# A change to a kernel

A Trainium2 kernel in raw Bass. Each change is traced through the code before it is run; then its result is given, and at the end why.

## The inputs

From the reference program:

~~~python
kernel_name = 'mk_xattn_ffn_d1_seqx_r2_a49de9'
~~~

The reference program's inputs, by name, type and shape:

~~~text
x: float32 [2, 2048, 512]
ctx_768: float32 [2, 77, 384]
L0_xattn_Wq: float32 [512, 512]
L0_xattn_Wk: float32 [384, 512]
L0_xattn_Wv: float32 [384, 512]
L0_xattn_Wo: float32 [512, 512]
L0_xattn_bo: float32 [512]
L0_ffn_gate_w: float32 [8, 512]
L0_ffn_w1: float32 [8, 512, 2048]
L0_ffn_w2: float32 [8, 2048, 512]
~~~

## The kernel

This version passes the check below. Parts that the changes do not touch are left out, as marked.

~~~python
import concourse.bass as bass
from concourse import mybir
from concourse.alu_op_type import AluOpType as ALU
from contextlib import ExitStack
F32 = mybir.dt.float32
F32R = mybir.dt.float32r
BF16 = mybir.dt.bfloat16
U32 = mybir.dt.uint32
ACT = mybir.ActivationFunctionType
AX = mybir.AxisListType
P = 128
B, S, D = 2, 2048, 512
H, HD = 8, 64
J, CK = 77, 384
E, F = 8, 2048
CAP = 2 * S // E
KD, KC, KF = D // P, CK // P, F // P
HJ = H * J
HALF = HJ // 2
MAIN, REST = 6 * J, 2 * J
PAIR = 2 * J
CH = [(c * P, min(P, HJ - c * P)) for c in range(-(-HJ // P))]
NCH = len(CH)
WC = NCH * P
TPB = 2
NT = S // P
NBLK = B * NT // TPB
COLS = B * E
CT = CAP // P
EPS = 1e-5
CAND = 3
ROUNDS = 15
NV = 5
def xattn_expert_choice(nc, x, ctx, wq, wk, wv, wo, bo, gate_w, w1, w2, out):
    xn2_rows = nc.dram_tensor("xn2_rows", (B * S, D), F32, kind="Internal").ap()
# ... lines 36 to 39 left out
    top = ExitStack()
    with top:
        def sb(scope, name, shape, dt=F32):
            return scope.enter_context(nc.sbuf_tensor(name, shape, dt))
        def sem(name):
            return top.enter_context(nc.semaphore(name))
        ident = sb(top, "ident", [P, P])
        ones_bf = sb(top, "ones_bf", [P, P], BF16)
        before_bf = sb(top, "before_bf", [P, P], BF16)
        col_iota = sb(top, "col_iota", [P, P], BF16)
        quarter_iota = sb(top, "quarter_iota", [P, CT], BF16)
        part_iota = sb(top, "part_iota", [P, 1], BF16)
# ... lines 52 to 57 stand in the diff
        tok_idx = sb(top, "tok_idx", [P, COLS, CT], U32)
        tok_gate = sb(top, "tok_gate", [P, COLS, CT])
        XB = sb(top, "XB", [P, 2, TPB, D])
        rows_in = XB[:].rearrange("p b t d -> p (b t) d")
        assert 2 * TPB == CT
        ps = top.enter_context(nc.psum_tensor("ps", [P, 8, 512], F32))
# ... lines 64 to 69 left out
        cnt = sb(top, "cnt", [P, E * CAND], BF16)
# ... lines 71 to 98 left out
        BH = sb(attn, "BH", [P, B, NCH, D], F32R)
        BL = sb(attn, "BL", [P, B, NCH, D], F32R)
# ... lines 101 to 114 left out
        c_const = sem("c_const")
# ... lines 116 to 126 left out
        def fold_bufs(n):
            kind, b, c = folds[n]
            pair = ps[:, 2 * (n % 4):2 * (n % 4) + 2, :]
            if kind == "A":
                src = pair[:, :, 0:HALF]
                hi, lo = (t[:, b, c, :].rearrange("p (h j) -> p h j", h=2) for t in (AH, AL))
            else:
                src = pair[:, 0, :]
                hi, lo = BH[:, b, c, :], BL[:, b, c, :]
            return src, hi, lo
        with nc.Block() as block:
            @block.sync
            def _(sp):
# ... lines 140 to 145 left out
                for t in range(TPB):
                    sp.dma_start(bo_rows[:, t, :], bo.partition_broadcast(P)).then_inc(d_bo, 16)
                sp.wait_ge(d_bo, 16 * TPB)
            @block.gpsimd
            def _(pool):
# ... lines 151 to 155 left out
                pool.wait_ge(c_zero, 2)
                pool.affine_select(out=before_bf[:], in_=before_f[:], compare_op=ALU.is_gt, fill=0.0, base=0,
                                   pattern=[[1, P]], channel_multiplier=-1).then_inc(c_const, 1)
# ... lines 159 to 164 stand in the diff
                          allow_small_or_imprecise_dtypes=True).then_inc(c_const, 1)
                pool.iota(part_iota[:], pattern=[[0, 1]], base=0, channel_multiplier=1,
                          allow_small_or_imprecise_dtypes=True).then_inc(c_const, 1)
                pool.iota(tile_iota[:], pattern=[[NT, B], [0, E], [1, NT]], base=0, channel_multiplier=0,
                          allow_small_or_imprecise_dtypes=True).then_inc(c_const, 1)
            @block.tensor
            def _(pe):
# ... lines 172 to 193 left out
                for t in range(KD):
                    bank = (0, 1, 6, 7)[t]
# ... lines 196 to 218 left out
            def _(act):
                for n in range(len(folds)):
                    act.wait_ge(p_fold, n + 1)
                    src, hi, _ = fold_bufs(n)
                    nc.scalar.activation(hi, src, ACT.Copy).then_inc(e_hi, 1)
            @block.vector
            def _(dve):
# ... lines 226 to 232 left out
                for m, (dst, step, bank) in enumerate(((kx, 0, 2), (vx, PAIR, 4))):
                    dve.wait_ge(p_kv, m + 1)
                    for t in range(KD):
                        for h in range(2):
                            at = step * t + h * J
# ... lines 238 to 246 left out
                for n in range(len(folds)):
                    dve.wait_ge(e_hi, n + 1)
                    src, hi, lo = fold_bufs(n)
                    nc.vector.tensor_tensor(lo, src, hi.bitcast(F32), ALU.subtract).then_inc(e_lo, 1)
        init.close()
        tiles = ExitStack()
        XR = sb(tiles, "XR", [P, 2, TPB, D])
        XN = sb(tiles, "XN", [P, TPB, D])
        xTh = sb(tiles, "xTh", [P, TPB, D], F32R)
        xTl = sb(tiles, "xTl", [P, TPB, D], F32R)
        PR = sb(tiles, "PR", [P, TPB, H, J])
        pTh = sb(tiles, "pTh", [P, TPB, NCH, P], F32R)
        pTl = sb(tiles, "pTl", [P, TPB, NCH, P], F32R)
        X1 = sb(tiles, "X1", [P, 2, TPB, D])
        XN2 = sb(tiles, "XN2", [P, 2, TPB, D])
        xn2T = sb(tiles, "xn2T", [P, TPB, D])
        st1 = sb(tiles, "st1", [P, TPB, 6])
        mv1 = sb(tiles, "mv1", [P, TPB, 2])
        rs1 = sb(tiles, "rs1", [P, TPB])
        ve1 = sb(tiles, "ve1", [P, TPB])
        st2 = sb(tiles, "st2", [P, TPB, 6])
# ... lines 268 to 273 stand in the diff
        gmax = sb(tiles, "gmax", [P, TPB])
        gexp = sb(tiles, "gexp", [P, TPB, E])
        gsub = sb(tiles, "gsub", [P, TPB, E])
        gsum = sb(tiles, "gsum", [P, TPB])
        grec = sb(tiles, "grec", [P, TPB])
        d_x = [sem(f"d_x{i}") for i in range(2)]
# ... lines 280 to 290 stand in the diff
        def steps(eng, body):
            for i in range(FIRST, LOOP[0]):
                body(i, i % 2, i // 2, lambda n: 0 <= n < NBLK)
            with eng.Fori(LOOP[0] // 2, LOOP[1] // 2, 1) as k:
                for u in range(2):
# ... lines 296 to 316 stand in the diff
            if not isinstance(i, int):
                return None
            k = (i - GATED) * SLOTS + slot - (SLOTS - 1)
            return k if 0 <= k < ROUNDS else None
# ... lines 321 to 327 stand in the diff
            ins.then_inc(s_link, 1)
            nc.vector.wait_ge(s_link, chained[0])
        def u32(t):
            return t[:].bitcast(U32)
        def spread(t):
            return t[:].unsqueeze(2).broadcast_to([P, E, NT])
        def each_cand(t):
# ... lines 335 to 341 stand in the diff
            dve.wait_ge(s_kept, n)
            nc.vector.tensor_reduce(best[:], kept[:], AX.X, ALU.max).then_inc(s_best, 1)
            dve.wait_ge(s_best, n)
            nc.vector.tensor_tensor(thr[:], thr[:], best[:], ALU.max).then_inc(s_thr, 1)
        def dve_round(dve, b, k):
            n = b * ROUNDS + k + 1
            if k == 0:
                dve.wait_ge(v_gate, (b + 1) * (NBLK // B))
# ... lines 350 to 364 left out
            nc.vector.tensor_tensor(hit[:], probs[:, b].unsqueeze(2).broadcast_to(shape),
                                    cand[:].unsqueeze(3).broadcast_to(shape), ALU.is_ge).then_inc(s_hit, 1)
            nc.vector.tensor_scalar(u32(bits), u32(bits), 2, None, ALU.logical_shift_right).then_inc(s_bits, 1)
            dve.wait_ge(s_hit, n)
            with nc.allow_low_precision(reason="counts up to 16 are exact in bfloat16"):
                nc.vector.tensor_reduce(cnt[:], hit[:].rearrange("p e m t -> p (e m) t"), AX.X,
# ... lines 371 to 377 stand in the diff
            nc.vector.tensor_tensor(tied[:], probs[:, b], spread(thr), ALU.is_equal)
            link(nc.vector.tensor_tensor(above[:], probs[:, b], spread(thr), ALU.is_gt))
            with nc.allow_low_precision(reason="counts up to 16 are exact in bfloat16"):
                nc.vector.tensor_reduce(cnt[:, 0:E], above[:], AX.X, ALU.add).then_inc(s_mask, 1)
        def pe_before(pe, b, m):
            pe.wait_ge(s_mask, 2 * b + m + 1)
            inside, sums, counts, _ = choice(BANK[b])
            if m == 0:
                nc.tensor.matmul(counts[:, 0:E], ones_bf[:], cnt[:, 0:E], start=True, stop=True)
            flat = (tied, chosen)[m][:].rearrange("p c t -> p (c t)")
            nc.tensor.matmul(inside, before_bf[:], flat, start=True, stop=True)
            nc.tensor.matmul(sums, ones_bf[:], flat, start=True, stop=True).then_inc(s_before, 1)
        def dve_places(dve, b, m):
            dve.wait_ge(s_before, 2 * b + m + 1)
            inside, sums, _, _ = choice(BANK[b])
            link(nc.vector.tensor_tensor_scan(run[:].rearrange("p c t -> p (c t)"),
                                              chain[:].rearrange("p c t -> p (c t)"), sums, 0.0, ALU.mult, ALU.add))
            link(nc.vector.tensor_tensor(run2[:], run[:], sums.rearrange("p (c t) -> p c t", t=NT), ALU.subtract))
            nc.vector.tensor_tensor(place[:], run2[:], inside.rearrange("p (c t) -> p c t", t=NT),
                                    ALU.add).then_inc(s_placed, 1)
            dve.wait_ge(s_placed, 2 * b + m + 1)
        def dve_chosen(dve, b):
            dve.wait_ge(s_before, 2 * b + 1)
            nc.vector.tensor_scalar(room[:], choice(BANK[b])[2][:, 0:E], -1.0, float(CAP), ALU.mult, ALU.add)
            dve_places(dve, b, 0)
            link(nc.vector.tensor_tensor(q1[:], place[:], spread(room), ALU.is_lt))
            link(nc.vector.tensor_tensor(q2[:], q1[:], tied[:], ALU.mult))
            nc.vector.tensor_tensor(chosen[:], q2[:], above[:], ALU.add).then_inc(s_mask, 1)
# ... lines 406 to 423 left out
        def dve_vals(b):
            shape = [P, E * NT, CT]
            def each(t):
                return t.unsqueeze(2).broadcast_to(shape)
            link(nc.vector.tensor_tensor(inq[:].rearrange("p c t q -> p (c t) q"),
                                         each(quarter[:].rearrange("p c t -> p (c t)")),
                                         quarter_iota[:].unsqueeze(1).broadcast_to(shape), ALU.is_equal))
            numbers = [part_iota[:].broadcast_to([P, E * NT]), tile_iota[:, b].rearrange("p e t -> p (e t)"),
                       *(g[:].rearrange("p c t -> p (c t)") for g in gp)]
            for v, number in enumerate(numbers):
                last = nc.vector.tensor_tensor(vals[:, b, :, :, v, :].rearrange("p c t q -> p (c t) q"),
                                               inq[:].rearrange("p c t q -> p (c t) q"), each(number), ALU.mult)
            last.then_inc(s_vals, 1)
# ... lines 437 to 440 left out
        def dve_one_hot(c):
            shape = [P, NT, P]
            nc.vector.tensor_tensor(hot[:], rows_flat[:, bass.ds(c * NT, NT)].unsqueeze(2).broadcast_to(shape),
                                    col_iota[:].unsqueeze(1).broadcast_to(shape), ALU.is_equal).then_inc(h_hot, 1)
        def pe_lookup(pe, c, bank):
            pe.wait_ge(h_hot, c + 1)
            for t in range(NT):
                last = nc.tensor.matmul(choice(bank)[3], hot[:, t, :],
                                        vals_flat[:, bass.ds(c * (NT * NV * CT) + t * NV * CT, NV * CT)],
                                        start=(t == 0), stop=(t == NT - 1))
            last.then_inc(h_used, 1)
        def dve_found(dve, c, bank):
            dve.wait_ge(h_used, c + 1)
            nc.vector.tensor_copy(found[:].rearrange("p v q -> p (v q)"), choice(bank)[3]).then_inc(h_found, 1)
            dve.wait_ge(h_found, c + 1)
            nc.vector.tensor_tensor(fsum[:], found[:, 2, :], found[:, 3, :], ALU.add).then_inc(h_fsum, 1)
            nc.vector.scalar_tensor_tensor(out=flat_idx[:, bass.ds(c * CT, CT)], in0=found[:, 1, :], scalar=float(P),
                                           in1=found[:, 0, :], op0=ALU.mult, op1=ALU.add)
            dve.wait_ge(h_fsum, c + 1)
            nc.vector.tensor_tensor(flat_gate[:, bass.ds(c * CT, CT)], fsum[:], found[:, 4, :],
                                    ALU.add).then_inc(h_idx, 1)
# ... lines 462 to 474 left out
        def sp_weights(sp, i, e, g, wait):
# ... lines 476 to 478 left out
            sp.dma_start(w1_raw[:, g % 2], a).then_inc(f_raw[g % 2], 16)
            sp.dma_start(w2_raw[:, g % 2], b).then_inc(f_raw[g % 2], 16)
        def sp_attention(sp):
            def step(i, u, half, has):
# ... lines 483 to 489 left out
                for kind, n in lanes:
                    if kind == "x":
# ... lines 492 to 498 stand in the diff
                        free = sp.snap(n - 1)
                        if early(i, n, 2):
                            sp.wait_ge(v_x1, free)
                        sp.dma_start(XR[:, 1 - u], src).then_inc(d_xr[1 - u], 16)
                    else:
# ... lines 504 to 510 stand in the diff
            def early(i, n, k):
                return n >= k if isinstance(n, int) else True
            for n in range(2):
                sp.dma_start(XB[:, n], x_blk[n]).then_inc(d_x[n], 16)
# ... lines 515 to 519 left out
            for i in range(NBLK - 4, LAST + 1):
                step(i, i % 2, i // 2, lambda n: 0 <= n < NBLK)
                if i == NBLK - 4:
# ... lines 523 to 547 stand in the diff
            nc.scalar.activation(gexp[:], gsub[:], ACT.Exp).then_inc(a_gexp, 1)
# ... lines 549 to 569 stand in the diff
        def stats(src, st, done):
            for t in range(TPB):
                last = nc.vector.bn_stats(st[:, t, :], src[:, t, :])
            last.then_inc(done, 1)
# ... lines 574 to 584 stand in the diff
            nc.vector.tensor_reduce(gmax[:], scores, AX.X, ALU.max).then_inc(v_gmax, 1)
            dve.wait_ge(v_gmax, n + 1)
            nc.vector.tensor_tensor(gsub[:], scores, gmax[:].unsqueeze(2).broadcast_to([P, TPB, E]),
                                    ALU.subtract).then_inc(v_gsub, 1)
        def dve_gate(dve, n):
            dve.wait_ge(a_gexp, n + 1)
            nc.vector.tensor_reduce(gsum[:], gexp[:], AX.X, ALU.add).then_inc(v_gsum, 1)
            dve.wait_ge(v_gsum, n + 1)
            nc.vector.reciprocal(grec[:], gsum[:]).then_inc(v_grec, 1)
            dve.wait_ge(v_grec, n + 1)
            b, pair = n // (NBLK // B), n % (NBLK // B) if isinstance(n, int) else n & (NBLK // B - 1)
            flat = probs[:].rearrange("p b e t -> p (b e t)")
            for t in range(TPB):
                to = b * (E * NT) + pair * TPB + t
# ... lines 599 to 631 stand in the diff
                elif has(i - 2):
# ... lines 633 to 699 stand in the diff
            for t in range(TPB):
                for dk in range(KD):
                    last = nc.tensor.matmul(scores[:, t, :], xn2T[:, t, dk * P:(dk + 1) * P], gwT[:, dk, :],
                                            start=(dk == 0), stop=(dk == KD - 1))
            last.then_inc(p_g, 1)
        def pe_xn2T(u):
            for t in range(TPB):
                for dk in range(KD):
                    last = nc.tensor.transpose(ps[:, 6 + t, dk * P:(dk + 1) * P],
                                               XN2[:, u, t, dk * P:(dk + 1) * P], ident[:])
            last.then_inc(p_xn2T, 1)
        def pe_attention(pe):
            def three(psum, pairs, **kw):
                n = len(pairs)
                for k, (wh, wl, mh, ml) in enumerate(pairs):
                    nc.tensor.matmul(psum, wh, mh, start=(k == 0), stop=False, **kw)
# ... lines 716 to 744 stand in the diff
                        batch = i // (NBLK // B)
                        base = [batch * KD * HJ + dk * HJ for dk in range(KD)]
                    else:
                        base0 = pe.snap(i // (NBLK // B) * (KD * HJ))
# ... lines 749 to 773 stand in the diff
                        for dk in range(KD):
                            last = nc.tensor.transpose(ps[:, 6 + t, dk * P:(dk + 1) * P],
                                                       XN[:, t, dk * P:(dk + 1) * P], ident[:])
                    last.then_inc(p_xT, 1)
                if has(i - 1):
                    pe.wait_ge(v_pTl, i)
                    if has(i - 2):
                        pe.wait_ge(v_x1, i - 1)
                    n = i - 1
                    if isinstance(n, int):
                        batch = n // (NBLK // B)
                        base = [(batch * NCH + c) * D for c in range(NCH)]
                    else:
                        base0 = pe.snap(n // (NBLK // B) * (NCH * D))
                        base = [base0 + c * D for c in range(NCH)]
                    fh, fl = (m[:].rearrange("p b k n -> p (b k n)") for m in (BH, BL))
                    for t in range(TPB):
                        last = three(ps[:, 4 + t, :],
# ... lines 792 to 807 stand in the diff
        ffn = ExitStack()
        SLOTS1, SLOTS2 = 4, 8
# ... lines 810 to 821 left out
        EB = KD * CAP
# ... lines 823 to 838 left out
        def pool_experts(pool):
            def gather(i, first):
                if not first:
                    passed(pool, f_rows, i * CT * 16)
                pool.wait_ge(h_idx, i + 1)
# ... lines 844 to 850 stand in the diff
                    passed(pool, f_tr, i * KD)
                src = xn2_rows[0:S, :] if first else xn2_rows
                for c in range(CT):
                    pool.indirect_dma_start(out=rows_in[:, c, :], out_offset=None, in_=src,
                                            in_offset=bass.IndirectOffsetOnAxis(ap=gidx[:, c:c + 1], axis=0),
                                            ).then_inc(f_rows, 16)
            def body(i, more):
                if more:
                    gather(i + 1, False)
                pool.tensor_copy(sidx[:], flat_idx[:, bass.ds(i * CT, CT)]).then_inc(f_sidx, 1)
# ... lines 861 to 863 left out
                for c in range(CT):
                    pool.indirect_dma_start(out=out_rows,
                                            out_offset=bass.IndirectOffsetOnAxis(ap=sidx[:, c:c + 1], axis=0),
                                            in_=Y[:, c, :], in_offset=None, compute_op=ALU.add,
                                            ).then_inc(f_scat, 16)
# ... lines 869 to 875 stand in the diff
            columns(pool, body)
        def act_experts(act):
            def weights(i, f, wait1, wait2):
# ... lines 879 to 881 left out
                if wait1 is not None:
                    act.wait_ge(f_up, wait1)
                nc.scalar.activation(w1h[:, f % SLOTS1], w1_raw[:, g % 2, :, j * P:(j + 1) * P],
                                     ACT.Copy).then_inc(f_w1h, 1)
                if wait2 is not None:
                    act.wait_ge(f_down, wait2)
                nc.scalar.activation(w2h[:, f % SLOTS2], w2_raw[:, g % 2, j, :], ACT.Copy).then_inc(f_w2h, 1)
            def token_chunk(i, k, bank):
                act.wait_ge(f_tr, i * KD + k + 1)
                half = (i & 1) * EB
                nc.scalar.activation(flat_eTh[:, bass.ds(half + k * CAP, CAP)], ps[:, bank, :],
                                     ACT.Copy).then_inc(f_eTh, 1)
            def body(i, more):
# ... lines 895 to 913 left out
                for c in range(CT // 2, CT):
                    last = nc.scalar.activation(Y[:, c, :], ps[:, c, :], ACT.Copy,
                                                scale=flat_gate[:, bass.ds(i * CT + c, 1)])
                last.then_inc(f_ya, 1)
# ... lines 918 to 923 stand in the diff
        def dve_experts(dve):
            def weights(f, n):
                g, j = divmod(f, GF)
                dve.wait_ge(f_w1h, n + 1)
                nc.vector.tensor_tensor(w1l[:, f % SLOTS1], w1_raw[:, g % 2, :, j * P:(j + 1) * P],
                                        w1h[:, f % SLOTS1].bitcast(F32), ALU.subtract).then_inc(f_w1l, 1)
                dve.wait_ge(f_w2h, n + 1)
                nc.vector.tensor_tensor(w2l[:, f % SLOTS2], w2_raw[:, g % 2, j, :],
                                        w2h[:, f % SLOTS2].bitcast(F32), ALU.subtract).then_inc(f_w2l, 1)
            def token_chunk(i, k, bank):
                dve.wait_ge(f_eTh, i * KD + k + 1)
                at = bass.ds((i & 1) * EB + k * CAP, CAP)
                nc.vector.tensor_tensor(flat_eTl[:, at], ps[:, bank, :], flat_eTh[:, at].bitcast(F32),
                                        ALU.subtract).then_inc(f_eTl, 1)
            def body(i, more):
# ... lines 939 to 976 left out
                for c in range(CT // 2):
                    last = nc.vector.tensor_scalar(Y[:, c, :], ps[:, c, :], flat_gate[:, bass.ds(i * CT + c, 1)],
                                                   None, ALU.mult)
                last.then_inc(f_yd, 1)
# ... lines 981 to 988 stand in the diff
            columns(dve, body)
        def pe_experts(pe):
            def transposes(i, k, bank):
# ... lines 992 to 1026 left out
            def body(i, more):
                halves[0] = (i & 1) * EB if isinstance(i, int) else pe.snap((i & 1) * EB)
                for f in range(KF):
# ... lines 1030 to 1036 stand in the diff
                        pe.wait_ge(a_xn2T, NBLK)
                        pe_gate(gate_sc7)
                    if q is not None and q - 1 in ROUNDS_AT:
# ... lines 1040 to 1097 left out
~~~

## The check

Each version is built for the chip and then run in the instruction-level simulator with its race detector on. The run must end, and the outputs must be finite and agree with the reference within bounds. A version can fail by a data race, a semaphore race, a deadlock, NaN or inf, wrong values, a read of memory that it has not written, or a refusal by the build. The simulator fills memory that was never written with NaN and refuses most reads of bytes that still belong to an earlier tile.

## Change 1, to the kernel above

~~~diff
--- before.py
+++ after.py
@@ -52,6 +52,7 @@
         tile_iota = sb(top, "tile_iota", [P, B, E, NT], BF16)
         eps_c = sb(top, "eps_c", [P, TPB])
         pow_c = sb(top, "pow_c", [P, TPB])
+        minus_c = sb(top, "minus_c", [P, TPB])
         bo_rows = sb(top, "bo_rows", [P, TPB, D])
         gwT = sb(top, "gwT", [P, KD, E])
         probs = sb(top, "probs", [P, B, E, NT])
@@ -159,6 +160,7 @@
                 pool.memset(ones_bf[:], 1.0).then_inc(c_const, 1)
                 pool.memset(eps_c[:], EPS).then_inc(c_const, 1)
                 pool.memset(pow_c[:], -0.5).then_inc(c_const, 1)
+                pool.memset(minus_c[:], -1.0).then_inc(c_const, 1)
                 pool.iota(col_iota[:], pattern=[[1, P]], base=0, channel_multiplier=0,
                           allow_small_or_imprecise_dtypes=True).then_inc(c_const, 1)
                 pool.iota(quarter_iota[:], pattern=[[1, CT]], base=0, channel_multiplier=0,
@@ -268,6 +270,9 @@
         mv2 = sb(tiles, "mv2", [P, TPB, 2])
         rs2 = sb(tiles, "rs2", [P, TPB])
         ve2 = sb(tiles, "ve2", [P, TPB])
+        nb1 = sb(tiles, "nb1", [P, TPB])
+        nb2 = sb(tiles, "nb2", [P, TPB])
+        nmax = sb(tiles, "nmax", [P, TPB, H])
         smax = sb(tiles, "smax", [P, TPB, H])
         ssum = sb(tiles, "ssum", [P, TPB * H])
         srec = sb(tiles, "srec", [P, TPB * H])
@@ -280,11 +285,11 @@
         d_xr = [sem(f"d_xr{i}") for i in range(2)]
         d_x1 = [sem(f"d_x1{i}") for i in range(2)]
         d_xn2 = [sem(f"d_xn2{i}") for i in range(2)]
-        (v_st1, v_mv1, g_ve1, g_rs1, v_xn, p_xT, a_xTh, v_xTl, p_s, v_max, v_sub, a_exp, v_sum, v_rec, g_prob,
-         p_pT, a_pTh, v_pTl, p_o, g_xr, v_x1, v_st2, v_mv2, g_ve2, g_rs2, v_xn2, p_xn2T, a_xn2T, p_g,
-         v_gmax, v_gsub, a_gexp, v_gsum, v_grec, v_gate) = (sem(n) for n in (
-             "v_st1 v_mv1 g_ve1 g_rs1 v_xn p_xT a_xTh v_xTl p_s v_max v_sub a_exp v_sum v_rec g_prob "
-             "p_pT a_pTh v_pTl p_o g_xr v_x1 v_st2 v_mv2 g_ve2 g_rs2 v_xn2 p_xn2T a_xn2T p_g "
+        (v_st1, v_mv1, g_ve1, g_rs1, g_nb1, a_xn, p_xT, a_xTh, v_xTl, p_s, v_max, v_nmax, a_exp, v_rec, g_prob,
+         p_pT, a_tails, v_tails, a_pTh, v_pTl, p_o, g_xr, v_x1, v_st2, v_mv2, g_ve2, g_rs2, g_nb2, a_xn2, p_xn2T,
+         a_xn2T, p_g, v_gmax, v_gsub, a_gexp, v_gsum, v_grec, v_gate) = (sem(n) for n in (
+             "v_st1 v_mv1 g_ve1 g_rs1 g_nb1 a_xn p_xT a_xTh v_xTl p_s v_max v_nmax a_exp v_rec g_prob "
+             "p_pT a_tails v_tails a_pTh v_pTl p_o g_xr v_x1 v_st2 v_mv2 g_ve2 g_rs2 g_nb2 a_xn2 p_xn2T a_xn2T p_g "
              "v_gmax v_gsub a_gexp v_gsum v_grec v_gate").split())
         FIRST, LAST = -2, NBLK
         LOOP = (4, NBLK // B + 2)
@@ -296,21 +301,19 @@
                     body(2 * k + u, u, k, lambda n: True)
             for i in range(LOOP[1], LAST + 1):
                 body(i, i % 2, i // 2, lambda n: 0 <= n < NBLK)
-        def scores(t, part):
-            return (ps[:, 2 * t, 0:MAIN], ps[:, 1, t * REST:(t + 1) * REST])[part]
-        SCORES = (ps[:, 0:4:2, 0:MAIN].rearrange("p t (h j) -> p t h j", j=J),
-                  ps[:, 1, 0:TPB * REST].rearrange("p (t h j) -> p t h j", t=TPB, j=J))
-        HEADS = ((0, MAIN // J), (MAIN // J, H))
+        def tile_scores(t):
+            return ps[:, 2 * t:2 * t + 2, 0:HALF].rearrange("p s (h j) -> p s h j", j=J)
         TAIL = CH[-1][1]
-        tails = ps[0:TAIL, 3, 0:TPB * P].rearrange("p (t q) -> p t q", q=P)
-        gate_sc, gate_sc7 = (ps[:, bank, 0:TPB * E].rearrange("p (t e) -> p t e", e=E) for bank in (3, 7))
+        tails = ps[0:TAIL, 1:3, HALF:HALF + P]
+        gate_sc = ps[:, 3, HALF:HALF + TPB * E].rearrange("p (t e) -> p t e", e=E)
+        gate_sc7 = ps[:, 7, 0:TPB * E].rearrange("p (t e) -> p t e", e=E)
         (s_init, s_bits, s_cand, s_hit, s_cnt, s_tot, s_kept, s_best, s_thr, s_link, s_mask, s_before, s_placed, s_vals, h_hot,
          h_used, h_found, h_fsum, h_idx) = (sem(n) for n in (
              "s_init s_bits s_cand s_hit s_cnt s_tot s_kept s_best s_thr s_link s_mask s_before s_placed s_vals h_hot "
              "h_used h_found h_fsum h_idx").split())
-        SLOTS = 4
+        SLOTS = 3
         GATED = NBLK // B + 2
-        CHOICE = GATED + (ROUNDS + 1) // SLOTS
+        CHOICE = GATED + ROUNDS // SLOTS
         def at(i, n):
             return isinstance(i, int) and i == n
         def round_at(i, slot):
@@ -321,7 +324,9 @@
         def choice(bank):
             inside, sums = ps[:, bank, 128:128 + E * NT], ps[:, bank, 256:256 + E * NT]
             return inside, sums, ps[:, bank, 384:384 + E * CAND], ps[:, bank, 416:416 + NV * CT]
-        BANK = (3, 7)
+        BANK = (0, 7)
+        def round_bank(b, k):
+            return BANK[1] if b == 1 else 0 if k % SLOTS == 0 else 3
         chained = [0]
         def link(ins):
             chained[0] += 1
@@ -335,7 +340,7 @@
             return t.unsqueeze(2).broadcast_to([P, E, CAND])
         def dve_narrow(dve, b, k):
             n = b * ROUNDS + k + 1
-            counts = choice(BANK[b])[2].rearrange("p (e m) -> p e m", m=CAND)
+            counts = choice(round_bank(b, k))[2].rearrange("p (e m) -> p e m", m=CAND)
             dve.wait_ge(s_tot, n)
             nc.vector.scalar_tensor_tensor(out=kept[:], in0=counts, scalar=float(CAP), in1=cand[:],
                                            op0=ALU.is_ge, op1=ALU.mult).then_inc(s_kept, 1)
@@ -371,7 +376,7 @@
                                         ALU.add).then_inc(s_cnt, 1)
         def pe_round(pe, b, k):
             pe.wait_ge(s_cnt, b * ROUNDS + k + 1)
-            nc.tensor.matmul(choice(BANK[b])[2], ones_bf[:], cnt[:], start=True, stop=True).then_inc(s_tot, 1)
+            nc.tensor.matmul(choice(round_bank(b, k))[2], ones_bf[:], cnt[:], start=True, stop=True).then_inc(s_tot, 1)
         def dve_masks(dve, b):
             dve_narrow(dve, b, ROUNDS - 1)
             dve.wait_ge(s_thr, (b + 1) * ROUNDS)
@@ -492,7 +497,7 @@
                         src = x_blk[n]
                         free = sp.snap(n - 1)
                         if early(i, n, 2):
-                            sp.wait_ge(v_xn, free)
+                            sp.wait_ge(a_xn, free)
                         sp.dma_start(XB[:, u], src).then_inc(d_x[u], 16)
                     elif kind == "xr":
                         src = x_blk[n]
@@ -504,7 +509,7 @@
                         to1, to2, done = out_blk[n], xn2_blk[n], sp.snap(n + 1)
                         sp.wait_ge(v_x1, done)
                         sp.dma_start(to1, X1[:, u]).then_inc(d_x1[u], 16)
-                        sp.wait_ge(v_xn2, done)
+                        sp.wait_ge(a_xn2, done)
                         sp.dma_start(to2, XN2[:, u]).then_inc(d_xn2[u], 16)
             def has_(has, n):
                 return has(n) if isinstance(n, int) else True
@@ -523,25 +528,30 @@
                     for g in range(2):
                         sp_weights(sp, 0, 0, g, False)
             step(LAST + 1, (LAST + 1) % 2, (LAST + 1) // 2, lambda n: 0 <= n < NBLK)
-        def pool_rstd(pool, mv, ve, rs, ready, mid, done, n):
+        def pool_rstd(pool, mv, ve, rs, nb, ready, mid, scaled, done, used, n):
             pool.wait_ge(ready, n + 1)
+            if not isinstance(n, int) or n > 0:
+                pool.wait_ge(used, n)
+            pool.tensor_tensor(nb[:], mv[:, :, 0], minus_c[:], ALU.mult)
             pool.tensor_tensor(ve[:], mv[:, :, 1], eps_c[:], ALU.add).then_inc(mid, 1)
             pool.wait_ge(mid, n + 1)
-            pool.tensor_tensor(rs[:], ve[:], pow_c[:], ALU.pow).then_inc(done, 1)
+            pool.tensor_tensor(rs[:], ve[:], pow_c[:], ALU.pow).then_inc(scaled, 1)
+            pool.wait_ge(scaled, n + 1)
+            pool.tensor_tensor(nb[:], nb[:], rs[:], ALU.mult).then_inc(done, 1)
         def pool_attention(pool):
             def step(i, u, half, has):
                 if has(i - 1):
                     pool.wait_ge(d_xr[1 - u], 16 * half + 16 * u)
                     pool.tensor_tensor(XR[:, 1 - u], XR[:, 1 - u], bo_rows[:], ALU.add).then_inc(g_xr, 1)
                 if has(i - 2):
-                    pool_rstd(pool, mv2, ve2, rs2, v_mv2, g_ve2, g_rs2, i - 2)
+                    pool_rstd(pool, mv2, ve2, rs2, nb2, v_mv2, g_ve2, g_rs2, g_nb2, a_xn2, i - 2)
                 if has(i + 2):
-                    pool_rstd(pool, mv1, ve1, rs1, v_mv1, g_ve1, g_rs1, i + 2)
+                    pool_rstd(pool, mv1, ve1, rs1, nb1, v_mv1, g_ve1, g_rs1, g_nb1, a_xn, i + 2)
                 if has(i):
-                    pool.wait_ge(v_rec, i + 1)
-                    p = PR[:].rearrange("p t h j -> p (t h) j")
-                    pool.tensor_tensor(p, p, srec[:].unsqueeze(2).broadcast_to([P, TPB * H, J]),
-                                       ALU.mult).then_inc(g_prob, 1)
+                    for t in range(TPB):
+                        pool.wait_ge(v_rec, 2 * i + t + 1)
+                        over = srec[:, t * H:(t + 1) * H].unsqueeze(2).broadcast_to([P, H, J])
+                        pool.tensor_tensor(PR[:, t], PR[:, t], over, ALU.mult).then_inc(g_prob, 1)
             steps(pool, step)
         def act_gate_exp(act, n):
             act.wait_ge(v_gsub, n + 1)
@@ -549,21 +559,42 @@
         def act_xn2T(act, n):
             act.wait_ge(p_xn2T, n + 1)
             nc.scalar.activation(xn2T[:], ps[:, 6:8, :], ACT.Copy).then_inc(a_xn2T, 1)
+        def act_normalise(act, src, rs, nb, dst, ready, done, n):
+            act.wait_ge(ready, n + 1)
+            for t in range(TPB):
+                last = nc.scalar.activation(dst[:, t, :], src[:, t, :], ACT.Identity, bias=nb[:, t:t + 1],
+                                            scale=rs[:, t:t + 1])
+            last.then_inc(done, 1)
         def act_attention(act):
+            def exp(i, t):
+                act.wait_ge(v_nmax, 2 * i + t + 1)
+                for h in range(H):
+                    last = nc.scalar.activation(PR[:, t, h, :], tile_scores(t)[:, h // 4, h % 4, :], ACT.Exp,
+                                                bias=nmax[:, t, h:h + 1], scale=HD ** -0.5,
+                                                accum_out=ssum[:, t * H + h:t * H + h + 1])
+                last.then_inc(a_exp, 1)
             def step(i, u, half, has):
                 if has(i - 1):
                     act.wait_ge(p_pT, i)
+                    nc.scalar.activation(pTh[0:TAIL, :, NCH - 1, :], tails, ACT.Copy).then_inc(a_tails, 1)
                     nc.scalar.activation(pTh[:, :, 0:NCH - 1, :],
-                                         ps[:, 6:8, :].rearrange("p t (c q) -> p t c q", q=P), ACT.Copy)
-                    nc.scalar.activation(pTh[0:TAIL, :, NCH - 1, :], tails, ACT.Copy).then_inc(a_pTh, 1)
+                                         ps[:, 6:8, :].rearrange("p t (c q) -> p t c q", q=P),
+                                         ACT.Copy).then_inc(a_pTh, 1)
+                if has(i - 3):
+                    act_gate_exp(act, i - 3)
+                if has(i - 2):
+                    if not isinstance(i, int) or i >= 4:
+                        act.wait_ge(d_xn2[u], 16 * half - 16)
+                    act_normalise(act, X1[:, u], rs2, nb2, XN2[:, u], g_nb2, a_xn2, i - 2)
+                if has(i):
+                    exp(i, 0)
                 if has(i + 1):
                     act.wait_ge(p_xT, i + 2)
                     nc.scalar.activation(xTh[:], ps[:, 6:8, :], ACT.Copy).then_inc(a_xTh, 1)
                 if has(i):
-                    act.wait_ge(v_sub, i + 1)
-                    nc.scalar.activation(PR[:], PR[:], ACT.Exp, scale=HD ** -0.5).then_inc(a_exp, 1)
-                if has(i - 3):
-                    act_gate_exp(act, i - 3)
+                    exp(i, 1)
+                if has(i + 2):
+                    act_normalise(act, XB[:, u], rs1, nb1, XN, g_nb1, a_xn, i + 2)
                 if has(i - 2):
                     act_xn2T(act, i - 2)
             steps(act, step)
@@ -574,11 +605,6 @@
         def aggregate(st, mv, done):
             for t in range(TPB):
                 last = nc.vector.bn_aggr(mv[:, t, :], st[:, t, :])
-            last.then_inc(done, 1)
-        def normalise(src, mv, rs, dst, done):
-            for t in range(TPB):
-                last = nc.vector.tensor_scalar(dst[:, t, :], src[:, t, :], mv[:, t, 0:1], rs[:, t:t + 1],
-                                               ALU.subtract, ALU.mult)
             last.then_inc(done, 1)
         def dve_gate_scores(dve, n, scores):
             dve.wait_ge(p_g, n + 1)
@@ -599,33 +625,44 @@
                 last = nc.vector.tensor_scalar(flat[:, bass.ds(to, E, step=NT)], gexp[:, t, :],
                                                grec[:, t:t + 1], None, ALU.mult)
             last.then_inc(v_gate, 1)
+        def dve_x1(dve, n, u, stored):
+            dve.wait_ge(p_o, n + 1)
+            dve.wait_ge(g_xr, n + 1)
+            if stored is not None:
+                dve.wait_ge(d_x1[u], stored)
+            nc.vector.tensor_tensor(X1[:, u], ps[:, 4:6, :], XR[:, u], ALU.add).then_inc(v_x1, 1)
+            dve.wait_ge(v_x1, n + 1)
+            stats(X1[:, u], st2, v_st2)
         def dve_attention(dve):
             def step(i, u, half, has):
+                if round_at(i, 0) is not None:
+                    dve_round(dve, 0, round_at(i, 0))
+                if at(i, CHOICE + 1):
+                    dve_chosen(dve, 0)
                 if has(i - 1):
+                    dve.wait_ge(a_tails, i)
+                    nc.vector.tensor_tensor(pTl[0:TAIL, :, NCH - 1, :], tails,
+                                            pTh[0:TAIL, :, NCH - 1, :].bitcast(F32),
+                                            ALU.subtract).then_inc(v_tails, 1)
                     dve.wait_ge(a_pTh, i)
                     nc.vector.tensor_tensor(pTl[:, :, 0:NCH - 1, :],
                                             ps[:, 6:8, :].rearrange("p t (c q) -> p t c q", q=P),
-                                            pTh[:, :, 0:NCH - 1, :].bitcast(F32), ALU.subtract)
-                    nc.vector.tensor_tensor(pTl[0:TAIL, :, NCH - 1, :], tails,
-                                            pTh[0:TAIL, :, NCH - 1, :].bitcast(F32),
-                                            ALU.subtract).then_inc(v_pTl, 1)
-                if round_at(i, 0) is not None:
-                    dve_round(dve, 0, round_at(i, 0))
+                                            pTh[:, :, 0:NCH - 1, :].bitcast(F32), ALU.subtract).then_inc(v_pTl, 1)
+                if round_at(i, 1) is not None:
+                    dve_round(dve, 0, round_at(i, 1))
                 if at(i, CHOICE + 1):
+                    dve_places(dve, 0, 1)
                     dve_rows(dve, 0)
-                if at(i, CHOICE + 2):
-                    dve_found(dve, 0, BANK[0])
+                    dve_vals(0)
+                    dve_one_hot(0)
+                if has(i - 3):
+                    dve_gate_scores(dve, i - 3, gate_sc)
                 if has(i - 2):
-                    dve.wait_ge(p_o, i - 1)
-                    dve.wait_ge(g_xr, i - 1)
-                    if not isinstance(i, int) or i >= 4:
-                        dve.wait_ge(d_x1[u], 16 * half - 16)
-                        dve.wait_ge(d_xn2[u], 16 * half - 16)
-                    nc.vector.tensor_tensor(X1[:, u], ps[:, 4:6, :], XR[:, u], ALU.add).then_inc(v_x1, 1)
-                    dve.wait_ge(v_x1, i - 1)
-                    stats(X1[:, u], st2, v_st2)
+                    dve_x1(dve, i - 2, u, 16 * half - 16 if not isinstance(i, int) or i >= 4 else None)
                 if has(i + 2):
                     dve.wait_ge(d_x[u], 16 * half + 32)
+                    if has(i + 1):
+                        dve.wait_ge(g_nb1, i + 2)
                     if has(i - 2):
                         dve.wait_ge(v_st2, i - 1)
                     stats(XB[:, u], st1, v_st1)
@@ -633,67 +670,46 @@
                     dve.wait_ge(v_st2, i - 1)
                 if has(i - 2):
                     aggregate(st2, mv2, v_mv2)
-                if has(i + 2):
-                    dve.wait_ge(v_st1, i + 3)
-                if has(i - 2):
-                    dve.wait_ge(g_rs2, i - 1)
-                    normalise(X1[:, u], mv2, rs2, XN2[:, u], v_xn2)
-                if round_at(i, 1) is not None:
-                    dve_round(dve, 0, round_at(i, 1))
-                if has(i + 2):
-                    aggregate(st1, mv1, v_mv1)
+                if at(i, CHOICE + 1):
+                    dve_found(dve, 0, BANK[0])
                 if has(i):
-                    dve.wait_ge(p_s, i + 1)
-                    for sc, (h0, h1) in zip(SCORES, HEADS):
-                        last = nc.vector.tensor_reduce(smax[:, :, h0:h1], sc, AX.X, ALU.max)
-                    last.then_inc(v_max, 1)
-                    dve.wait_ge(v_max, i + 1)
-                    for sc, (h0, h1) in zip(SCORES, HEADS):
-                        top_of = smax[:, :, h0:h1].unsqueeze(3).broadcast_to([P, TPB, h1 - h0, J])
-                        last = nc.vector.tensor_tensor(PR[:, :, h0:h1, :], sc, top_of, ALU.subtract)
-                    last.then_inc(v_sub, 1)
-                if has(i - 3):
-                    dve_gate_scores(dve, i - 3, gate_sc)
-                if round_at(i, 2) is not None:
-                    dve_round(dve, 0, round_at(i, 2))
-                if at(i, CHOICE):
-                    dve_masks(dve, 0)
+                    for t in range(TPB):
+                        if t == 0 and has(i + 2):
+                            dve.wait_ge(v_st1, i + 3)
+                        dve.wait_ge(p_s, 2 * i + t + 1)
+                        nc.vector.tensor_reduce(smax[:, t, :].rearrange("p (s h) -> p s h", s=2), tile_scores(t),
+                                                AX.X, ALU.max).then_inc(v_max, 1)
+                        if t == 0 and has(i + 2):
+                            aggregate(st1, mv1, v_mv1)
+                        dve.wait_ge(v_max, 2 * i + t + 1)
+                        nc.vector.tensor_scalar(nmax[:, t, :], smax[:, t, :], -HD ** -0.5, None,
+                                                ALU.mult).then_inc(v_nmax, 1)
+                        if t == 0 and has(i - 3):
+                            dve_gate(dve, i - 3)
+                else:
+                    if has(i + 2):
+                        dve.wait_ge(v_st1, i + 3)
+                        aggregate(st1, mv1, v_mv1)
+                    if has(i - 3):
+                        dve_gate(dve, i - 3)
                 if has(i + 1):
                     dve.wait_ge(a_xTh, i + 2)
                     nc.vector.tensor_tensor(xTl[:], ps[:, 6:8, :], xTh[:].bitcast(F32),
                                             ALU.subtract).then_inc(v_xTl, 1)
                 if has(i):
-                    dve.wait_ge(a_exp, i + 1)
-                    nc.vector.tensor_reduce(ssum[:], PR[:].rearrange("p t h j -> p (t h) j"), AX.X,
-                                            ALU.add).then_inc(v_sum, 1)
-                    dve.wait_ge(v_sum, i + 1)
-                    nc.vector.reciprocal(srec[:], ssum[:]).then_inc(v_rec, 1)
-                if has(i + 2):
-                    dve.wait_ge(g_rs1, i + 3)
-                    if has(i + 1):
-                        dve.wait_ge(p_xT, i + 2)
-                    normalise(XB[:, u], mv1, rs1, XN, v_xn)
-                if has(i - 3):
-                    dve_gate(dve, i - 3)
-                if round_at(i, 3) is not None:
-                    dve_round(dve, 0, round_at(i, 3))
+                    for t in range(TPB):
+                        dve.wait_ge(a_exp, 2 * i + t + 1)
+                        nc.vector.reciprocal(srec[:, t * H:(t + 1) * H],
+                                             ssum[:, t * H:(t + 1) * H]).then_inc(v_rec, 1)
+                if round_at(i, 2) is not None:
+                    dve_round(dve, 0, round_at(i, 2))
                 if at(i, GATED + 1):
                     dve_gate_parts(0)
                 if at(i, CHOICE):
-                    dve_chosen(dve, 0)
-                    dve_places(dve, 0, 1)
-                if at(i, CHOICE + 1):
-                    dve_vals(0)
-                    dve_one_hot(0)
+                    dve_masks(dve, 0)
             steps(dve, step)
-            u = (NBLK - 1) % 2
-            dve.wait_ge(p_o, NBLK)
-            dve.wait_ge(g_xr, NBLK)
-            dve.wait_ge(d_x1[u], 16 * (NBLK // 2 - 1))
-            dve.wait_ge(d_xn2[u], 16 * (NBLK // 2 - 1))
-            nc.vector.tensor_tensor(X1[:, u], ps[:, 4:6, :], XR[:, u], ALU.add).then_inc(v_x1, 1)
-            dve.wait_ge(v_x1, NBLK)
-            stats(X1[:, u], st2, v_st2)
+            dve_x1(dve, NBLK - 1, (NBLK - 1) % 2, 16 * (NBLK // 2 - 1))
+            dve.wait_ge(g_nb2, NBLK - 1)
             dve.wait_ge(v_st2, NBLK)
             aggregate(st2, mv2, v_mv2)
         def pe_gate(scores):
@@ -716,29 +732,37 @@
                     nc.tensor.matmul(psum, wh, ml, start=False, stop=False, **kw)
                     last = nc.tensor.matmul(psum, wl, mh, start=False, stop=(k == n - 1), **kw)
                 return last
+            def second_norm(i, u, has):
+                pe.wait_ge(a_xn2, i - 1)
+                if has(i + 1):
+                    pe.wait_ge(v_xTl, i + 2)
+                pe_xn2T(u)
             def step(i, u, half, has):
-                if round_at(i - 1, 3) is not None:
-                    pe_round(pe, 0, round_at(i - 1, 3))
+                if round_at(i - 1, 2) is not None:
+                    pe_round(pe, 0, round_at(i - 1, 2))
                 if at(i, CHOICE + 1):
-                    pe_before(pe, 0, 1)
-                    pe.wait_ge(s_placed, 2)
-                if at(i, CHOICE + 2):
-                    pe.wait_ge(s_vals, 1)
-                    pe_lookup(pe, 0, BANK[0])
+                    pe_before(pe, 0, 0)
                 if has(i - 1):
-                    pe.wait_ge(g_prob, i)
+                    pe.wait_ge(g_prob, 2 * i - 1)
                     if has(i - 3):
                         pe.wait_ge(a_xn2T, i - 2)
                     elif has(i):
                         pe.wait_ge(v_xTl, i + 1)
-                    if has(i - 4):
-                        pe.wait_ge(v_gsub, i - 3)
                     flat = PR[:].rearrange("p t h j -> p (t h j)")
                     for t in range(TPB):
+                        if t:
+                            pe.wait_ge(g_prob, 2 * i)
                         for c, (c0, n) in enumerate(CH):
                             dst = tails[:, t, :] if c == NCH - 1 else ps[:, 6 + t, c0:c0 + P]
                             last = nc.tensor.transpose(dst, flat[:, t * HJ + c0:t * HJ + c0 + n], ident[:])
                     last.then_inc(p_pT, 1)
+                if has(i - 3):
+                    pe.wait_ge(a_xn2T, i - 2)
+                    pe_gate(gate_sc)
+                if round_at(i, 0) is not None:
+                    pe_round(pe, 0, round_at(i, 0))
+                if at(i, CHOICE + 1):
+                    pe_before(pe, 0, 1)
                 if has(i):
                     pe.wait_ge(v_xTl, i + 1)
                     if isinstance(i, int):
@@ -749,25 +773,21 @@
                         base = [base0 + dk * HJ for dk in range(KD)]
                     fh, fl = (m[:].rearrange("p b k n -> p (b k n)") for m in (AH, AL))
                     for t in range(TPB):
-                        for part, (c0, n) in enumerate(((0, MAIN), (MAIN, REST))):
-                            last = three(scores(t, part),
+                        for part in range(2):
+                            if has(i - 1) and (t, part) == (0, 1):
+                                pe.wait_ge(v_tails, i)
+                            if has(i - 3) and (t, part) == (1, 1):
+                                pe.wait_ge(v_gsub, i - 2)
+                            if round_at(i, 1) is not None and (t, part) == (1, 1):
+                                pe_round(pe, 0, round_at(i, 1))
+                            last = three(ps[:, 2 * t + part, 0:HALF],
                                          [(xTh[:, t, dk * P:(dk + 1) * P], xTl[:, t, dk * P:(dk + 1) * P],
-                                           fh[:, bass.ds(base[dk] + c0, n)], fl[:, bass.ds(base[dk] + c0, n)])
+                                           fh[:, bass.ds(base[dk] + part * HALF, HALF)],
+                                           fl[:, bass.ds(base[dk] + part * HALF, HALF)])
                                           for dk in range(KD)])
-                        if t == 0 and round_at(i, 0) is not None:
-                            pe_round(pe, 0, round_at(i, 0))
-                    last.then_inc(p_s, 1)
-                if round_at(i, 1) is not None:
-                    pe_round(pe, 0, round_at(i, 1))
-                if has(i - 3):
-                    pe.wait_ge(a_xn2T, i - 2)
-                    if at(i, CHOICE + 2):
-                        pe.wait_ge(h_found, 1)
-                    if has(i - 1):
-                        pe.wait_ge(v_pTl, i)
-                    pe_gate(gate_sc)
+                        last.then_inc(p_s, 1)
                 if has(i + 1):
-                    pe.wait_ge(v_xn, i + 2)
+                    pe.wait_ge(a_xn, i + 2)
                     if has(i - 1):
                         pe.wait_ge(v_pTl, i)
                     for t in range(TPB):
@@ -792,16 +812,15 @@
                                      [(pTh[0:k, t, c, :], pTl[0:k, t, c, :],
                                        fh[0:k, bass.ds(base[c], D)], fl[0:k, bass.ds(base[c], D)])
                                       for c, (_, k) in enumerate(CH)])
-                        if t == 0 and round_at(i, 2) is not None:
-                            pe_round(pe, 0, round_at(i, 2))
-                        if t == 0 and at(i, CHOICE):
-                            pe_before(pe, 0, 0)
+                        if t == 0 and has(i - 2) and not at(i, NBLK):
+                            second_norm(i, u, has)
                     last.then_inc(p_o, 1)
-                if has(i - 2):
-                    pe.wait_ge(v_xn2, i - 1)
-                    if has(i + 1):
-                        pe.wait_ge(v_xTl, i + 2)
-                    pe_xn2T(u)
+                elif has(i - 2):
+                    second_norm(i, u, has)
+                if at(i, CHOICE + 1):
+                    pe.wait_ge(s_vals, 1)
+                    pe_lookup(pe, 0, BANK[0])
+                    second_norm(i, u, has)
             steps(pe, step)
         tiles.close()
         attn.close()
@@ -844,7 +863,7 @@
                 pool.tensor_copy(gidx[:], flat_idx[:, bass.ds(i * CT, CT)]).then_inc(f_gidx, 1)
                 passed(pool, f_gidx, i + 1)
                 if first:
-                    pool.wait_ge(v_xn, NBLK)
+                    pool.wait_ge(a_xn, NBLK)
                     for u in range(2):
                         pool.wait_ge(d_xn2[u], 16 * NBLK // B // 2)
                 else:
@@ -869,7 +888,7 @@
                     passed(pool, f_scat, (i * CT + c + 1) * 16)
                 pool.sem_inc(f_yfree, 1)
             gather(0, True)
-            pool_rstd(pool, mv2, ve2, rs2, v_mv2, g_ve2, g_rs2, NBLK - 1)
+            pool_rstd(pool, mv2, ve2, rs2, nb2, v_mv2, g_ve2, g_rs2, g_nb2, a_xn2, NBLK - 1)
             for u in range(2):
                 pool.wait_ge(d_xn2[u], 16 * NBLK // 2)
                 pool.wait_ge(d_x1[u], 16 * NBLK // 2)
@@ -918,6 +937,9 @@
             act.wait_ge(p_o, NBLK)
             for f in range(2):
                 weights(0, f, None, None)
+            u = (NBLK - 1) % 2
+            act.wait_ge(d_xn2[u], 16 * (NBLK // 2 - 1))
+            act_normalise(act, X1[:, u], rs2, nb2, XN2[:, u], g_nb2, a_xn2, NBLK - 1)
             for k in range(KD):
                 token_chunk(0, k, k)
             columns(act, body)
@@ -981,8 +1003,6 @@
             dve.sem_inc(f_yfree, 1)
             for f in range(2):
                 weights(f, f)
-            dve.wait_ge(g_rs2, NBLK)
-            normalise(X1[:, (NBLK - 1) % 2], mv2, rs2, XN2[:, (NBLK - 1) % 2], v_xn2)
             dve_gate_scores(dve, NBLK - 2, gate_sc7)
             for k in range(KD):
                 token_chunk(0, k, k)
@@ -1030,7 +1050,7 @@
                     up(i, f)
                     q = i * KF + f if isinstance(i, int) else None
                     if at(i, 0) and f == 0:
-                        pe.wait_ge(v_xn2, NBLK)
+                        pe.wait_ge(a_xn2, NBLK)
                         pe.wait_ge(v_gsub, NBLK - 1)
                         pe_xn2T((NBLK - 1) % 2)
                     if at(i, 0) and f == 1:
~~~

### Trace

1. The hunks in order.
- Top scope: `minus_c` [P, TPB] added, filled by a Pool memset that increments c_const.
- Tiles scope: `nb1`, `nb2`, `nmax` added.
- Semaphores: v_xn, v_sub, v_sum, v_xn2 go; g_nb1, a_xn, v_nmax, a_tails, v_tails, g_nb2, a_xn2 come.
- PSUM: tile t's scores take banks 2t and 2t+1, columns 0:308; tails take banks 1 and 2, columns 308:436; gate_sc takes bank 3 from column 308; `BANK = (0, 7)`; `round_bank` added; SLOTS 4 to 3; CHOICE altered.
- SP: waits on a_xn and a_xn2.
- Pool: `pool_rstd` forms -mean*rstd; probabilities are scaled per tile.
- ACT: both normalisations, and exp per head with bias and accumulator output.
- DVE: reordered, `dve_x1` factored out, reciprocal per tile.
- PE: transposes, rounds, gate, lookup and `second_norm` moved.
- Expert phase: the last normalisation goes to ACT; waits renamed.

2. Constants. NBLK = 2*16/2 = 16, GATED = 10, CHOICE = 10 + 15//3 = 15, LAST = 16. HJ = 616, HALF = 308 = 4*77, TAIL = 104. The semaphore tuple and its string list the same names in the same order. `-HD ** -0.5` is -0.125, so exp receives 0.125*s - 0.125*max, the old value.

3. `minus_c` is written in the first block and read in the attention phase. Nothing printed shows a c_const wait that the extra increment breaks.

4. `pool_rstd`, n = 0: no `used` wait, since nb is new. It writes nb, then ve with `mid`, then rs with `scaled`, then nb*rs. The first nb write has no increment of its own. The Trainium skill's GPSIMD page says core k keeps its own 16 partitions, and the hazard is reading partitions another core wrote; both nb instructions use the same partitions, and GPSIMD is described as strict FIFO per Q7. The waits on ve's and rs's later completions stand between them.
   For n > 0, `pool.wait_ge(used, n)` holds rs and nb until block n-1 is normalised.

5. Is mv overwritten too early? mv1 for block i+2 is aggregated after `dve.wait_ge(g_nb1, i + 2)`, so block i+1 is finished on Pool. mv2 for block i-2: DVE has passed `p_g >= i-2`, reached through a_xn2T, p_xn2T, a_xn2 and g_nb2 of block i-3. The tail of the loop has `dve.wait_ge(g_nb2, NBLK - 1)`.

6. XN, XB, X1, XN2. ACT normalises block i+2 into XN after p_xT >= i+2 in the same step. At i = -2 there is no earlier reader; at i = -1 it waits p_xT >= 1. XB is reloaded after a_xn, which implies the statistics were taken. XN2[u] waits d_xn2 >= 16*half-16; at i = 4 that is 16, block 0's store. PE's older read is covered by p_xn2T from the step before. X1[u] keeps its d_x1 wait, and the ACT reader of block i-4 is covered by the p_g chain of step 5.

7. Softmax buffers. exp(i, t) writes PR after p_pT >= i. ssum is overwritten after v_nmax of step i, which DVE issues after the reciprocals of i-1. nmax is rewritten after a_exp of i-1. srec(i) follows a_exp(i), which follows p_pT >= i and so g_prob >= 2i. First values: v_nmax 1 and 2, a_exp 1 and 2, v_rec 1 and 2; PE at i = 1 waits g_prob >= 1, then >= 2. These match one increment per tile.

8. Banks in a middle step. Tail transpose t = 0 writes bank 1 after g_prob >= 2i-1, so exp(i-1, 0) and its reduction are over. t = 1 writes bank 2 after g_prob >= 2i. Scores reach bank 1 only after v_tails >= i, and bank 2 comes later. exp(i, 0) reads banks 0 and 1 while DVE reduces 2 and 3. pe_gate writes bank 3 after exp(i-1, 1), and scores (1, 1) wait v_gsub >= i-2. Banks 6 and 7: pTh then pTl, `v_pTl` before xT, `v_xTl` before xn2T, a_xn2T before the next transposes. Does a score start flag spoil the tails or counts sharing its bank? It clears bits, not data, and no group there is still accumulating.

9. Rounds. k = (i-10)*3 + slot - 2. At i = 10 slot 2 gives k = 0, bank 0. DVE issues its count after both a_exp waits, and PE writes at the start of step 11. Slot 0 (k = 1) narrows from bank 0 before s_cnt, and PE waits that before scores. k = 1 and k = 2 use bank 3. Slot 1's matmul precedes scores (1, 1) and uses columns 384:408, clear of 0:308. DVE narrows it at the end of the step, after exp. Its next writer, pe_gate of i+1, follows the slot 2 round's s_cnt. k = 14 falls at i = 15, slot 1, and masks close step 15.

10. The removed `pe.wait_ge(s_placed, 2)` raises a question: at CHOICE+1, `pe_before(pe, 0, 1)` fills bank 0 columns 128:384, and scores in columns 0:308 would overwrite them while `dve_places(dve, 0, 1)` reads. But CHOICE+1 = 16 = NBLK, so `has(i)` is false and no scores are issued. The next bank 0 write is the lookup, after s_vals >= 1 and h_hot, both later on DVE than dve_places.

11. Step 16 for deadlock. DVE does chosen (s_before 1), tails, pTl, places, vals, one_hot, gate_scores(13), x1(14), aggregate, found. PE does before(0,0), transposes, gate(13), before(0,1), O(15) after v_x1 >= 15, lookup, second_norm. ACT does pTh, gexp(13), norm(14), xn2T(14). Every wait points to work already reachable. `not at(i, NBLK)` leaves second_norm to run once, after the lookup. The later token transposes of bank 0 need gathered rows, hence h_idx and the found read.

12. Steady cycle. PE's xT(i+1) needs a_xn from the previous ACT step. ACT's exp(i, 0) needs scores issued before xT. second_norm needs norm2(i-2), which Pool reaches before its g_prob work. No cycle. SP lane order is left out, but an x wait ahead of a needed XR load would already have stopped the old v_xn chain, which also ran through Pool after g_xr.

13. Expert entry. Pool does gather(0) on h_idx 1 and d_xn2 >= 64, then rstd(15) on v_mv2 16. ACT waits d_xn2[1] >= 112, the seven stores of blocks 1 to 13, then g_nb2 16. PE's a_xn2 >= 16 follows. The overlay of expert buffers on the closed tiles is in lines left out; only 80 bytes per partition are added there, and p_o 16 still precedes the first weight writes shown.

14. Operands: ACT bias and scale are [P, 1] fp32 in SBUF, its inputs SBUF or PSUM; Pool touches no PSUM.

15. Weighing: no printed line gives a fault. The riskiest new access is bank 0's reuse for the choice beside the scores; it is closed by CHOICE+1 = NBLK making `has(i)` false. What remains is the unseen memory overlay and the c_const counts. The forecast is a pass.

Verdict before the run: it passes the check (chance of passing: 84 in 100).

### Result

The version passed the check.

## Why change 1 passed

A near version failed with a data race:

~~~text
RaceCondition: Single-core race (core 0)
WRITE(mv2) without proper synchronization with prior op READ(mv2) which is Pool instruction #186, but this WRITE is only synchronized with Pool instructions through #185.
Prior Instruction I-810 :  PL TensorTensor wait:S[a_xn2]>=14 out=[dt.float32@nb2_set:[[2, 128], [1, 2]]] in=[dt.float32@mv2_set:[[4, 128], [2, 2]], dt.float32@minus_c_set:[[2, 128], [1, 2]]] op=AluOpType.mult 
Current Instruction I-2956 : DVE BNStatsAggregate wait:S[v_st2]>=16 out=[dt.float32@mv2_set:[[4, 128], [1, 2]]] in=[dt.float32@st2_set:[[12, 128], [1, 6]]] 
~~~

From that version to this one:

~~~diff
--- before.py
+++ after.py
@@ -710,4 +710,5 @@
             steps(dve, step)
             dve_x1(dve, NBLK - 1, (NBLK - 1) % 2, 16 * (NBLK // 2 - 1))
+            dve.wait_ge(g_nb2, NBLK - 1)
             dve.wait_ge(v_st2, NBLK)
             aggregate(st2, mv2, v_mv2)
~~~

The easiest place to break is the last statistics pass after the loop. `pool_rstd` now starts with `pool.tensor_tensor(nb[:], mv[:, :, 0], minus_c[:], ALU.mult)`, so Pool reads both halves of mv2. Inside the loop, DVE passes `dve_gate_scores(dve, i - 3, gate_sc)` before it aggregates block i-2. The p_g count it waits for follows a_xn2T, p_xn2T, a_xn2 and g_nb2 of block i-3, so Pool has left mv2.

For block 15 that chain is one block short: DVE has seen p_g 14, which covers block 13. `dve_x1` adds p_o 16 and g_xr 16. PE's `second_norm` for block 14 comes after the product that raises p_o 16, and Pool raises g_xr 16 just before `pool_rstd` for block 14.

`dve.wait_ge(g_nb2, NBLK - 1)` closes this: 15 increments mean block 14's Pool work is complete. Without it, the near run names Pool's mv2 read with `S[a_xn2]>=14`, block 14, against the aggregate with `S[v_st2]>=16`, block 15. It is ordered only through #185, likely the XR add.

The old kernel had `dve.wait_ge(g_rs2, i - 1)` on DVE before normalising. The rule, that a write needs an order after another engine's read, comes from the message and from the Trainium skill's overview of independent engines.

The trace in hindsight. The forecast was right. Step 5 decided it: it follows the p_g chain to block i-3 and then names `dve.wait_ge(g_nb2, NBLK - 1)`, the line whose absence failed in the near run. It does not spell out why p_o 16 and g_xr 16 are insufficient there. Recounted: CHOICE 15, d_xn2 112 for seven stores, 80 added bytes per partition in the tiles scope, k = 14 at i = 15 slot 1. Step 12 (SP lane order) and step 13 (memory overlay) rested on left-out lines; the pass settles them for the checker only. Neither version was run on a chip.

To carry over. When a normalisation moves to another engine and its waits leave with it, recheck the peeled last block: a chain that orders buffer reuse inside the loop may stop one block short there, so count the semaphore that shows the previous block's reader is done.
